# A change to a kernel

A Trainium2 kernel in raw Bass. Each change is traced through the code before it is run; then its result is given, and at the end why.

## The inputs

From the reference program:

~~~python
kernel_name = 'mk_flamingo_gated_d1_seqx_r4_2a2c68'
~~~

The reference program's inputs, by name, type and shape:

~~~text
x: float32 [4, 1024, 256]
ctx_1024: float32 [4, 77, 256]
g_xattn: float32 [1]
g_ffn: float32 [1]
L0_xattn_W_q: float32 [256, 256]
L0_xattn_b_q: float32 [256]
L0_xattn_W_k: float32 [256, 256]
L0_xattn_b_k: float32 [256]
L0_xattn_W_v: float32 [256, 256]
L0_xattn_b_v: float32 [256]
L0_xattn_W_o: float32 [256, 256]
L0_xattn_b_o: float32 [256]
L0_ffn_ln_g: float32 [256]
L0_ffn_ln_b: float32 [256]
L0_ffn_Wr: float32 [256, 7]
L0_ffn_W1: float32 [7, 256, 1024]
L0_ffn_W3: float32 [7, 256, 1024]
L0_ffn_W2: float32 [7, 1024, 256]
L0_ffn_W1s: float32 [256, 1024]
L0_ffn_W3s: float32 [256, 1024]
L0_ffn_W2s: float32 [1024, 256]
~~~

## The kernel

This version passes the check below. Parts that the changes do not touch are left out, as marked.

~~~python
from contextlib import ExitStack
import concourse.bass as bass
import concourse.mybir as mybir
F32 = mybir.dt.float32
F32R = mybir.dt.float32r
I32 = mybir.dt.int32
U32 = mybir.dt.uint32
ALU = mybir.AluOpType
ACT = mybir.ActivationFunctionType
AX = mybir.AxisListType
P = 128
B, S, D = 4, 1024, 256
SK = 77
H, DH = 16, 16
FF = 1024
E = 7
CAP = 732
EPS = 1e-5
T = B * S
N = 512
TT = N // P
NB = T // N
KD = D // P
NF = FF // P
NPAIR = H // 2
NG = 2
SLOT = 2 * DH
RT = 122
NR = CAP // RT
HALF = CAP // 2
NTT = T // P
NSL = E * NR
WCOLS = KD * FF
PIECE = 512
NPIECE = 3 * WCOLS // PIECE
# ... lines 36 to 46 stand in the diff
    def __init__(self, i, c):
        self.i, self.c = i, c
        self.n = i * 2 + c
    def at(self, n):
        return isinstance(self.n, int) and self.n == n
    def next(self):
        return Turn(self.i, 1) if self.c == 0 else Turn(self.i + 1, 0)
    def prev(self):
        return Turn(self.i, 0) if self.c == 1 else Turn(self.i - 1, 1)
def first_period(do, b):
# ... lines 57 to 68 left out
    do("transpose_x", n)
    do("maxima", b, 2)
# ... lines 71 to 76 stand in the diff
        do("scores", b, half)
    do("stack", n)
# ... lines 79 to 84 left out
    do("maxima_T", n)
    do("stack_maxima", n)
# ... lines 87 to 92 stand in the diff
    def nxt(step, *args):
        do(step, n, *args)
    def up(k):
        do("up", f, k)
# ... lines 97 to 109 stand in the diff
    up(2)
    do("project", b)
# ... lines 112 to 119 left out
    up(4)
    down(2)
    do("logits", b)
# ... lines 123 to 128 stand in the diff
    down(4)
    down(5)
    nxt("maxima", 3)
# ... lines 132 to 139 stand in the diff
    down(7)
    do("shared_out", f)
def last_period(do, b):
    f = b.prev()
    def up(n, e=f):
# ... lines 145 to 153 stand in the diff
    do("project", b)
# ... lines 155 to 161 left out
    up(5)
    do("logits", b)
# ... lines 164 to 193 stand in the diff
    def do(step, *args):
        if step in steps:
            steps[step](*args)
# ... lines 197 to 216 left out
    return p % 4 // 2
# ... lines 218 to 227 stand in the diff
    if b.at(1):
# ... lines 229 to 236 left out
class Steps:
    def __init__(self, eng, sem, base):
        self.eng, self.sem, self.base, self.k = eng, sem, base, 0
    def did(self, ins):
        self.k += 1
        ins.then_inc(self.sem, 1)
    def wait(self):
        self.eng.wait_ge(self.sem, self.base + self.k)
def build(nc, a, out):
# ... lines 246 to 248 left out
    def sb(name, shape, dt=F32):
        return ctx.enter_context(nc.sbuf_tensor(name, shape, dt))
    KB = 256
    AR = sb("split_operands", [P, 142 * KB], F32R)
    def ar(off_kb, *dims):
        n = 1
        for d in dims:
            n *= d
        v = AR[:, off_kb * KB:off_kb * KB + n]
        names = "abcd"[:len(dims)]
        if len(dims) == 1:
            return v
        return v.rearrange(f"p ({' '.join(names)}) -> p {' '.join(names)}", **dict(zip(names, dims)))
    W0 = ar(0, 2, 3, WCOLS)
    W1_ = ar(48, 2, 3, WCOLS)
# ... lines 264 to 269 left out
    hTs = [ar(130, 2, KD, N), ar(106, 2, KD, N)]
    gT = ar(114, 2, RING, N)
# ... lines 272 to 274 left out
    wrs = sb("router_split", [P, KD, 2 * E], F32R)
# ... lines 276 to 287 left out
    prob = [af(8, 2, N), af(12, 2, N), af(20, 2, N), sb("probabilities", [P, 2, N])]
# ... lines 289 to 297 left out
    stage = [af(0, WCOLS), af(8, WCOLS)]
    xg = [af(16, NR, D), af(22, NR, D)]
    ye = af(28, NR, D)
    rc = sb("recip_den", [P, N])
# ... lines 302 to 304 left out
    ctx_f = af(36, KD, B, SK)
# ... lines 306 to 313 stand in the diff
    bk = sb("bias_k", [P, KD])
    lng = sb("ln_gain", [P, KD])
    lnb = sb("ln_bias", [P, KD])
# ... lines 317 to 328 left out
    tabg = sb("gather_table", [P, NSL], I32)
    tabs = sb("scatter_table", [P, NSL], I32)
    tabw = sb("gate_table", [P, NSL])
    gidx = [sb("gather_now0", [P, NR], I32), sb("gather_now1", [P, NR], I32)]
    sidx = [sb("scatter_now0", [P, NR], I32), sb("scatter_now1", [P, NR], I32)]
    gw = [sb("gates_now0", [P, NR]), sb("gates_now1", [P, NR])]
# ... lines 335 to 371 stand in the diff
    stage_loaded = [sig["stage_loaded0"], sig["stage_loaded1"]]
    shared_loaded = [sig[f"shared_loaded{j}"] for j in range(3)]
    x_loaded = [sig["x_loaded0"], sig["x_loaded1"]]
    out_stored = [sig["out_stored0"], sig["out_stored1"]]
# ... lines 376 to 387 left out
    def matrix(e, m):
        buf = (e.c + m) % 2
        order = [(0, 0), (0, 2), (1, 1)] if buf == 0 else [(0, 1), (1, 0), (1, 2)]
        before = 16 if buf == 0 else 0
        return buf, (e.i * 3 + order.index((e.c, m)) + 1) * 16 + before
    def q_of(b):
        return hTs[0] if b.at(0) else qT
    def apart(eng):
        eng.sem_inc(sig["passed"], 1)
# ... lines 397 to 511 left out
    def _(pool):
        st = Steps(pool, sig["pool_const"], 0)
        def do(ins):
            st.did(ins)
            st.wait()
# ... lines 517 to 523 left out
        do(pool.affine_select(out=kneg, in_=kneg.bitcast(F32), compare_op=ALU.not_equal, fill=-1.0, base=0,
                              pattern=[[-1, H], [0, SK]], channel_multiplier=1))
# ... lines 526 to 528 left out
        do(pool.affine_select(out=lower[:, :], in_=mones[:, :], compare_op=ALU.is_gt, fill=0.0, base=0,
                              pattern=[[1, P]], channel_multiplier=-1))
# ... lines 531 to 573 left out
        def norm2(b):
            pool.wait_ge(sig["rstd2_ready"], b.n)
            pool.wait_ge(sig["mv2_ready"], b.n + 1)
            apart(pool)
            pool.tensor_scalar(vs[1][:, :], mv[1][:, :, 1], 1.0 + EPS, EPS * EPS, ALU.mult, ALU.add)\
# ... lines 579 to 615 stand in the diff
            for t in range(NR):
                pool.indirect_dma_start(xg[e.c][0:RT, t, :], None, zscr,
# ... lines 618 to 627 stand in the diff
            for half in range(2):
                if half == 1 and has_second_next(e):
                    pool.wait_ge(sig["xeT_ready"], (e.n + 1) * 2 * KD)
                    gather(e.next().next())
                pool.wait_ge(sig["acc_done"], T // P + (e.n * 2 + half + 1) * (NR // 2))
# ... lines 633 to 641 left out
    def _(act):
# ... lines 643 to 705 left out
        def attention_hi(b):
            act.wait_ge(sig["attn_done"], (b.n + 1) * NG)
            act.copy(q_of(b)[:, 0, 1], att[:, 1]).then_inc(sig["ah_ready"], 1)
        def transpose_z(b):
            for k in range(KD):
                act.wait_ge(sig["zT_ready"], b.n * KD + k + 1)
                act.activation(hTs[b.c][:, 0, k], bank[z_bank(b) + k][:, :], ACT.Identity, bias=lnb[:, k:k + 1],
# ... lines 713 to 719 stand in the diff
        def up(b, f):
            if f >= 1:
                hidden_hi(b, f - 1)
            act.wait_ge(sig["a_ready"], b.n * NF + f + 1)
            if f >= 2:
                act.wait_ge(sig["gmul_done"], b.n * NF + f - 1)
            act.activation(sil[f % 2], bank[2 * f % 3][:, :], ACT.Silu).then_inc(sig["sil_done"], 1)
        def last_hidden(b):
            hidden_hi(b, NF - 1)
        def split_piece(e, n):
# ... lines 730 to 734 left out
            act.copy(dst, stage[buf][:, j * PIECE:(j + 1) * PIECE]).then_inc(sig["wsplit_hi"], 1)
        def xe_hi(e, g):
            k, half = g % KD, g // KD
            ps = bank[XE_BANK[g] if e.at(0) else 7]
# ... lines 739 to 768 stand in the diff
            for n in range(2 * NF + 1):
                if n >= 1:
                    act.wait_ge(sig["gmul_done"], base + n)
                    act.copy(gT[:, 0, (n - 1) % RING, 0:HALF], gf[:, (n - 1) % 2, 0:HALF]).then_inc(sig["gh_ready"], 1)
                if n < 2 * NF:
                    act.wait_ge(sig["a_ready"], base + n + 1)
# ... lines 775 to 782 left out
    def _(dve):
# ... lines 784 to 822 left out
            st = Steps(dve, sig["dve_s1"], b.n * 7)
# ... lines 824 to 859 left out
            st = Steps(dve, sig["dve_s2"], b.n * 7)
# ... lines 861 to 877 left out
        def transpose_z(b):
            for k in range(KD):
                dve.wait_ge(sig["hl_ready"], b.n * KD + k)
                dve.wait_ge(sig["hh_ready"], b.n * KD + k + 1)
                dve.tensor_scalar(hf[:, :], bank[z_bank(b) + k][:, :], lng[:, k:k + 1], lnb[:, k:k + 1], ALU.mult, ALU.add)\
                   .then_inc(sig["hf_ready"], 1)
                dve.wait_ge(sig["hf_ready"], b.n * KD + k + 1)
                dve.tensor_tensor(hTs[b.c][:, 1, k], hf[:, :], hTs[b.c][:, 0, k].bitcast(F32), ALU.subtract)\
# ... lines 886 to 893 stand in the diff
               .then_inc(sig["gl_ready"], 1)
        def up(b, f):
            if f >= 1:
                hidden_lo(b, f - 1)
            dve.wait_ge(sig["b_ready"], b.n * NF + f + 1)
            dve.wait_ge(sig["sil_done"], b.n * NF + f + 1)
            if f >= 2:
# ... lines 901 to 906 stand in the diff
            for t in range(TT):
                dve.wait_ge(sig["acc_ready"], b.n * TT + t // 2 * 2 + 2)
# ... lines 909 to 992 stand in the diff
            ps = bank[XE_BANK[g] if e.at(0) else 7]
            dve.wait_ge(sig["xe_lo"], e.n * 4 + g)
            dve.wait_ge(sig["xe_hi"], e.n * 4 + g + 1)
            dve.tensor_scalar(hf[:, 0:HALF], ps[:, 0:HALF], lng[:, k:k + 1], lnb[:, k:k + 1], ALU.mult, ALU.add)\
               .then_inc(sig["xe_f"], 1)
# ... lines 998 to 1010 stand in the diff
            dve.tensor_copy(gw[e.c][0:RT, :], tabw[0:RT, bass.ds(e.n * NR, NR)]).then_inc(sig["gw_ready"], 1)
        def split_piece(e, n):
            m, j = n // 4, n % 4
            buf, _ = matrix(e, m)
            dve.wait_ge(sig["wsplit_hi"], e.n * NPIECE + 4 * NSTEP0 + n + 1)
            w = W1_ if e.c == 0 else W0
            cols = slice(j * PIECE, (j + 1) * PIECE)
            dve.tensor_tensor(w[:, 1, m, cols], stage[buf][:, cols], w[:, 0, m, cols].bitcast(F32), ALU.subtract)\
               .then_inc(sig["wsplit_lo"], 1)
        def y_out(e, half):
# ... lines 1021 to 1026 stand in the diff
                dve.tensor_scalar(ye[0:RT, r, :], bank[4 + t][0:RT, 0:D], gw[e.c][0:RT, r:r + 1], None, ALU.mult)\
                   .then_inc(sig["acc_done"], 1)
        def expert(e):
            base = NB * NF + e.n * 2 * NF
            dve.wait_ge(sig["acc_done"], T // P + e.n * NR)
# ... lines 1032 to 1035 left out
            for n in range(2 * NF + 1):
# ... lines 1037 to 1041 left out
                if n < 2 * NF:
# ... lines 1043 to 1045 left out
                    dve.tensor_tensor(gf[:, n % 2, 0:HALF], bank[2 * (n % 2) + 1][:, 0:HALF], sil[n % 2][:, 0:HALF],
                                      ALU.mult).then_inc(sig["gmul_done"], 1)
                if not e.at(E - 1) and n < NPIECE:
                    split_piece(e.next(), n)
                if not e.at(E - 1) and n in XT_AT:
                    xe_lo(e.next(), XT_AT.index(n))
# ... lines 1052 to 1059 stand in the diff
        def three(o, lhs, rhs, first, last):
            pe.matmul(o, lhs[0], rhs[0], start=first, stop=False)
# ... lines 1062 to 1135 left out
        def maxima_T(b):
            pe.wait_ge(sig["m_done"], (b.n + 1) * TT)
            for t in range(TT):
                mm = pe.transpose(bank[maxT_bank(b)][0:H, t * P:(t + 1) * P], mx[:, t], ident[:, :])
            mm.then_inc(sig["mT_ready"], 1)
        def pv(b, p):
            half = p // 4
            if p == 0:
                if b.at(0):
# ... lines 1145 to 1153 stand in the diff
            s = place_in_tile(p)
            for values in (True, False):
                for q in (p, p + 1):
                    for w in range(2):
                        at = column_tile(q, w)
                        mm = pe.matmul(bank[4 + 2 * half + (0 if values else 1)][at:at + SLOT, :],
# ... lines 1160 to 1177 left out
        def scores(b, half):
# ... lines 1179 to 1190 left out
            else:
# ... lines 1192 to 1199 stand in the diff
                    pe.wait_ge(sig["x1_ready"], b.n * TT + t - banks + 1)
                for k in range(KD):
                    mm = three(bank[project_bank(b, t)][:, 0:D], [q_of(b)[:, j, k, t * P:(t + 1) * P] for j in range(2)],
                               [wat[:, j, 3, k] for j in range(2)], k == 0, k == KD - 1)
                mm.then_inc(sig["oproj_ready"], 1)
        def transpose_z(b):
# ... lines 1206 to 1209 left out
            for k in range(KD):
                for t in range(TT):
                    if k == 0:
                        pe.wait_ge(sig["z_ready"], b.n * TT + t + 1)
                    mm = pe.transpose(bank[z_bank(b) + k][:, t * P:(t + 1) * P], zb[:, t, k * P:(k + 1) * P], ident[:, :])
                mm.then_inc(sig["zT_ready"], 1)
        def logits(b):
            if b.at(0):
                pe.wait_ge(sig["wr_ready"], 1)
# ... lines 1219 to 1232 stand in the diff
                pe.wait_ge(sig["wsplit_lo"], 4 * NSTEP0)
            for w, ready in ((0, sig["a_ready"]), (1, sig["b_ready"])):
                if w == 0 and f >= 2:
                    pe.wait_ge(sig["gmul_done"], b.n * NF + f - 1)
                if w == 1 and f >= 1:
                    pe.wait_ge(sig["sil_done"], b.n * NF + f)
                for k in range(KD):
                    mm = three(bank[(2 * f + w) % 3][:, :],
                               [W0[:, j, w, k * FF + f * P:k * FF + (f + 1) * P] for j in range(2)],
                               [hTs[b.c][:, j, k] for j in range(2)], k == 0, k == KD - 1)
                mm.then_inc(ready, 1)
        def down(b, f):
            pe.wait_ge(sig["gl_ready"], b.n * NF + f + 1)
            for t in range(TT):
# ... lines 1247 to 1250 left out
                pe.matmul(o, lhs[0], rhs[1], start=False, stop=False, skip_group_check=True)
# ... lines 1252 to 1283 stand in the diff
                          "logits_T": logits_T, "up": up, "down": down, "count": count, "place": place,
                          "first_tokens": first_tokens})
        def expert(e):
            base = NB * NF + e.n * 2 * NF
            w = W1_ if e.c == 0 else W0
            def down(n):
                half, f = n // NF, n % NF
# ... lines 1291 to 1344 left out
~~~

## The check

Each version is built for the chip and then run in the instruction-level simulator with its race detector on. The run must end, and the outputs must be finite and agree with the reference within bounds. A version can fail by a data race, a semaphore race, a deadlock, NaN or inf, wrong values, a read of memory that it has not written, or a refusal by the build. The simulator fills memory that was never written with NaN and refuses most reads of bytes that still belong to an earlier tile.

## Change 1, to the kernel above

~~~diff
--- before.py
+++ after.py
@@ -36,11 +36,13 @@
 RING = 4
 NCONST = 8
 NQST = 13
-XE_BANK = (1, 3, 4, 5)
+XE_BANK = (3, 4, 5, 3)
 XT_AT = (6, 8, 10, 12)
-OHB = 4
-OHV = 8
-TABLE_AT = 4
+NCHOOSE = 15
+NSLOTS = 10
+NASSIGN = 2 * TT
+NVAL = 3 * NSL
+POOL_PIECES = 8
 NSTEP0 = WCOLS // PIECE
 MAX_HEADS = ((0, 6), (6, 12), (12, 16))
 class Turn:
@@ -71,6 +73,7 @@
     do("maxima", b, 3)
     do("maxima_T", b)
     do("stack_maxima", b)
+    do("route_const")
     do("queries", n)
     do("first_scores", b)
     for half in range(2):
@@ -87,6 +90,9 @@
     do("norm2", b)
     do("transpose_z", b)
     do("first_scores", n)
+    do("logits", b)
+    do("logits_T", b)
+    do("choose", b)
     do("norm", n.next())
 def period(do, b):
     n, f = b.next(), b.prev()
@@ -97,13 +103,16 @@
     def down(k):
         do("down", f, k)
     nxt("keys")
+    if not b.at(1):
+        do("slots", f)
     do("scores", b, 0)
+    if b.at(1):
+        do("count", f)
+        do("counted", f)
+        do("slots", f)
     do("scores", b, 1)
-    if b.at(1):
-        do("logits", f)
     up(0)
-    if b.at(1):
-        do("logits_T", f)
+    do("place", f)
     do("attention_hi", b)
     up(1)
     nxt("transpose_x")
@@ -123,6 +132,7 @@
     up(5)
     do("logits_T", b)
     down(3)
+    do("choose", b)
     nxt("maxima", 1)
     up(6)
     nxt("maxima", 2)
@@ -132,8 +142,10 @@
     up(7)
     nxt("maxima_T")
     nxt("stack_maxima")
+    do("count", b)
     down(6)
     do("last_hidden", f)
+    do("counted", b)
     nxt("first_scores")
     if not b.at(NB - 2):
         do("norm", n.next())
@@ -145,9 +157,11 @@
         do("up", e, n)
     def down(n, e=f):
         do("down", e, n)
+    do("slots", f)
     do("scores", b, 0)
     do("scores", b, 1)
     up(0)
+    do("place", f)
     up(1)
     do("attention_hi", b)
     up(2)
@@ -164,30 +178,32 @@
     down(3)
     up(6)
     do("logits_T", b)
-    do("choose", 0)
+    do("choose", b)
+    do("first_pieces", 0)
     down(4)
     down(5)
     up(7)
+    do("count", b)
+    do("counted", b)
     down(6)
     do("last_hidden", f)
-    do("choose", 1)
+    do("slots", b)
+    do("first_pieces", 1)
     down(7)
     do("shared_out", f)
-    for k in range(NF):
+    up(0, b)
+    do("place", b)
+    do("table")
+    do("first_pieces", 2)
+    for k in range(1, NF):
         up(k, b)
-        if k == 0:
-            do("count")
-        if k == 1:
-            do("slots")
-        do("place", k, 0)
+        if k == NF - 1:
+            do("first_tokens", 0)
         if k >= 2:
             down(k - 2, b)
-        do("place", k, 1)
-        if k == TABLE_AT:
-            do("table")
     do("last_hidden", b)
-    do("first_tokens")
     down(NF - 2, b)
+    do("first_tokens", 1)
     down(NF - 1, b)
     do("shared_out", b)
 def token_blocks(eng, steps):
@@ -218,10 +234,10 @@
 def feature_at(h):
     p, w = h // 2, h % 2
     return h // 8 * P + column_tile(p, w) + place_in_tile(p) * DH
-def placed(k, part):
-    each = -(-2 * NTT // (2 * (TABLE_AT - 2)))
-    m = 2 * (k - 3) + part
-    return min(max(m, 0) * each, 2 * NTT), min(max(m + 1, 0) * each, 2 * NTT)
+def count_bank(b):
+    return 7 if b.at(0) else 4
+def place_bank(b):
+    return 5 if b.at(NB - 1) else 3
 def max_banks(b, t):
     if b.at(0):
         return (0, 1, 2) if t % 2 else (3, 4, 5)
@@ -306,8 +322,7 @@
     ident = sb("ident", [P, P])
     mones = sb("ones", [P, P])
     lower = sb("earlier_tokens", [P, P])
-    lgall = sb("logit_parts", [P, NTT, 2 * E])
-    lgs = sb("logits_T", [2 * E, N])
+    lgs = prob[3][0:2 * E, 0]
     tbo = af(19, D)
     bvb = af(39, D)[0:SK]
     bq = sb("bias_q", [P, KD])
@@ -335,37 +350,39 @@
     bank = [ctx.enter_context(nc.psum_tensor(f"bank{j}", [P, 512], F32)) for j in range(8)]
     kscr = nc.dram_tensor("k_scratch", (2, D, B * SK), F32).ap()
     zscr = nc.dram_tensor("z_scratch", (T, D), F32).ap()
-    at = {}
-    def rt(region_kb, *dims):
-        n = 1
-        for d in dims:
-            n *= d
-        off = at.get(region_kb, 0)
-        at[region_kb] = off + n
-        v = AF[:, region_kb * KB + off:region_kb * KB + off + n]
-        names = "abcd"[:len(dims)]
-        if len(dims) == 1:
-            return v
-        return v.rearrange(f"p ({' '.join(names)}) -> p {' '.join(names)}", **dict(zip(names, dims)))
-    r_lg, r_tmp, r_em8 = (rt(16, NTT, E) for _ in range(3))
-    r_oh = rt(16, 2, NTT, E)
-    r_tot, r_inc = (rt(16, 2 * NTT, E) for _ in range(2))
-    r_m, r_i, r_g = (rt(24, 2, NTT) for _ in range(3))
-    r_d, r_e2, r_tok = (rt(24, NTT) for _ in range(3))
-    r_pos, r_hi, r_lo, r_ge, r_ones = (rt(24, 2 * NTT) for _ in range(5))
-    r_iota = rt(24, P)
-    r_steps = rt(24, NR)
-    r_row = rc[:, 0:OHB * RT].rearrange("p (a b) -> p a b", a=OHB)
-    r_val = [rt(36, OHV, 2, NSL), rt(44, OHV, 2, NSL)]
-    assert at[16] <= 8 * KB and at[24] <= 4 * KB and at[36] <= 4 * KB
+    r_lg, r_tmp = sb("logits", [P, TT, E]), sb("route_tmp", [P, TT, E])
+    r_em8 = sb("expert_minus_8", [P, E])
+    r_oh = sb("one_hots", [P, 2, TT, E])
+    r_cum = [sb("counts_before0", [P, 2, TT, E]), sb("counts_before1", [P, 2, TT, E])]
+    r_m, r_i = sb("top_values", [P, 2, TT]), sb("top_experts", [P, 2, TT])
+    r_d, r_e2 = sb("top_difference", [P, TT]), sb("top_ratio", [P, TT])
+    r_g, r_gl = sb("gates", [P, 2, TT]), sb("gates_lo", [P, 2, TT])
+    r_gh = sb("gates_hi", [P, 2, TT], F32R)
+    r_tok = sb("token_numbers", [P, 2, TT])
+    r_inc = sb("positions_by_expert", [P, NASSIGN, E])
+    r_reach = sb("steps_reached", [P, NASSIGN, NR - 1])
+    r_pos, r_ge, r_hi, r_lo = (sb(f"slot_{n}", [P, NASSIGN]) for n in ("position", "steps", "column", "row"))
+    r_iota = sb("row_numbers", [P, P])
+    r_steps = sb("step_bounds", [P, NR - 1])
+    r_slot = sb("slot_numbers", [P, NR])
+    r_mask = sb("second_choices", [P, E, NR])
+    r_tab = sb("table_parts", [P, 2, 3, NSL])
+    def one_hot_rows(b):
+        return ar(96, NASSIGN, RT) if b.at(NB - 1) else \
+            gT[:, 0, 2:4].rearrange("p a n -> p (a n)")[:, 0:NASSIGN * RT].rearrange("p (n r) -> p n r", n=NASSIGN)
+    def one_hot_values(b):
+        return ar(100, 2, TT, 3, NSL) if b.at(NB - 1) else \
+            gT[:, 1, 2:4].rearrange("p a n -> p (a n)")[:, 0:NASSIGN * NVAL]\
+            .rearrange("p (c t k s) -> p c t k s", c=2, t=TT, k=3)
     names = """passed consts_loaded bk_loaded ctx_loaded wk_loaded wq_loaded wo_loaded stage_loaded0 stage_loaded1 shared_loaded0 shared_loaded1 shared_loaded2 x_loaded0 x_loaded1 ident_ready zeros_ready ones_ready pool_const
     tanh_done wsplit_hi wsplit_lo tbo_ready ctx_hi ctx_lo wr_hi wr_ready kps_ready k_hi k_lo k_stored vps_ready v_ready
     mv_ready rstd_pre rstd_ready xn_ready xb_ready xT_ready xh_ready xl_ready q_ready qh_ready ql_ready
     qst_loaded qst_rest_loaded kst_loaded kbd_loaded vst_ready m_ready m_done mT_ready mtr_ready
     scores_ready exp_done pv_done recip_done attn_done ah_ready al_ready oproj_ready x1_ready mv2_ready rstd2_pre rstd2_ready
-    z_ready z_stored zT_ready hh_ready hf_ready hl_ready lg_ready lgs_ready lgT_ready lg_done
+    z_ready z_stored zT_ready hh_ready hf_ready hl_ready lg_ready lgs_ready lgT_ready lg_low lg_done
     a_ready b_ready sil_done gmul_done gh_ready gl_ready acc_ready acc_done out_stored0 out_stored1
-    dve_s1 dve_s2 route_step r_onehots r_counts slots_ready rexp_done r_const tab_done oh_row oh_column oh_val oh_used
+    dve_s1 dve_s2 choose_step slot_step table_step r_onehots r_counts counts_read r_totals rexp_done gates_ready r_const
+    oh_row oh_column gate_parts oh_val placed place_added tok_next
     gather_idx gathered0 gathered1 scattered ye_free
     xeT_ready xe_hi xe_f xe_lo sidx_ready gw_ready""".split()
     sig = {n: sem(n) for n in names}
@@ -579,37 +596,49 @@
                 .then_inc(sig["rstd2_pre"], 1)
             pool.wait_ge(sig["rstd2_pre"], b.n + 1)
             pool.tensor_tensor(rstd[1][:, :], vs[1][:, :], nhalf[:, :], ALU.pow).then_inc(sig["rstd2_ready"], 1)
-        def route_const(ch):
-            if ch > 0:
-                return
-            pool.wait_ge(sig["lg_done"], NB)
-            pool.wait_ge(sig["z_stored"], 16 * NB)
-            pool.iota(r_em8, pattern=[[0, NTT], [1, E]], base=-8, channel_multiplier=0,
+        def route_const():
+            for c in range(2):
+                pool.memset(r_cum[c][:, :, :, :], 0.0).then_inc(sig["r_const"], 1)
+            pool.memset(r_tab[:, :, :, :], 0.0).then_inc(sig["r_const"], 1)
+            pool.iota(r_em8[:, :], pattern=[[1, E]], base=-8, channel_multiplier=0,
                       allow_small_or_imprecise_dtypes=True).then_inc(sig["r_const"], 1)
-            pool.iota(r_tok, pattern=[[P, NTT]], base=1, channel_multiplier=1,
+            pool.iota(r_tok[:, :, :], pattern=[[0, 2], [P, TT]], base=1, channel_multiplier=1,
                       allow_small_or_imprecise_dtypes=True).then_inc(sig["r_const"], 1)
-            pool.iota(r_iota, pattern=[[1, P]], base=0, channel_multiplier=0,
+            pool.iota(r_iota[:, :], pattern=[[1, P]], base=0, channel_multiplier=0,
                       allow_small_or_imprecise_dtypes=True).then_inc(sig["r_const"], 1)
-            pool.iota(r_steps, pattern=[[RT, NR]], base=RT, channel_multiplier=0,
+            pool.iota(r_steps[:, :], pattern=[[RT, NR - 1]], base=RT, channel_multiplier=0,
                       allow_small_or_imprecise_dtypes=True).then_inc(sig["r_const"], 1)
-            pool.memset(r_ones, 1.0).then_inc(sig["r_const"], 1)
-            for n in range(NPIECE):
+            pool.iota(r_slot[:, :], pattern=[[RT, NR]], base=0, channel_multiplier=1,
+                      allow_small_or_imprecise_dtypes=True).then_inc(sig["r_const"], 1)
+        def split_pieces(part):
+            for n in range(part * 4, min(part * 4 + 4, POOL_PIECES)):
                 m, j = n // 4, n % 4
                 cols = slice(j * PIECE, (j + 1) * PIECE)
                 pool.wait_ge(sig["wsplit_hi"], 4 * NSTEP0 + n + 1)
                 pool.tensor_tensor(W1_[:, 1, m, cols], stage[matrix(Turn(0, 0), m)[0]][:, cols],
                                    W1_[:, 0, m, cols].bitcast(F32), ALU.subtract).then_inc(sig["wsplit_lo"], 1)
-        def onehot_values():
-            pool.wait_ge(sig["slots_ready"], 1)
-            gall = r_g.rearrange("p c t -> p (c t)")
-            wide = lambda v: v.unsqueeze(2).broadcast_to([P, OHV, NSL])
-            for n in range(0, 2 * NTT, OHV):
-                v = r_val[n // OHV % 2]
-                pool.wait_ge(sig["oh_column"], n // OHV + 1)
-                pool.tensor_tensor(v[:, :, 0], v[:, :, 1], wide(r_tok[:, n % NTT:n % NTT + OHV]), ALU.mult)\
-                    .then_inc(sig["oh_val"], 1)
-                pool.wait_ge(sig["oh_val"], n // OHV * 2 + 1)
-                pool.tensor_tensor(v[:, :, 1], v[:, :, 1], wide(gall[:, n:n + OHV]), ALU.mult).then_inc(sig["oh_val"], 1)
+        def onehot_values(b):
+            wide = lambda v: v.unsqueeze(3).broadcast_to([P, 2, TT, NSL])
+            v = one_hot_values(b)
+            pool.wait_ge(sig["oh_column"], b.n + 1)
+            if b.at(0):
+                pool.wait_ge(sig["r_const"], 8)
+            pool.wait_ge(sig["tok_next"], b.n)
+            pool.tensor_tensor(v[:, :, :, 0], v[:, :, :, 2].bitcast(F32), wide(r_tok[:, :, :]), ALU.mult)\
+                .then_inc(sig["oh_val"], 1)
+            pool.wait_ge(sig["gates_ready"], b.n + 1)
+            apart(pool)
+            pool.tensor_scalar(r_gh[:, :, :], r_g[:, :, :], 1.0, None, ALU.mult).then_inc(sig["gate_parts"], 1)
+            pool.wait_ge(sig["gate_parts"], b.n * 2 + 1)
+            pool.tensor_tensor(r_gl[:, :, :], r_g[:, :, :], r_gh[:, :, :].bitcast(F32), ALU.subtract)\
+                .then_inc(sig["gate_parts"], 1)
+            pool.tensor_tensor(v[:, :, :, 1], v[:, :, :, 2].bitcast(F32), wide(r_gh[:, :, :].bitcast(F32)), ALU.mult)\
+                .then_inc(sig["oh_val"], 1)
+            pool.wait_ge(sig["gate_parts"], b.n * 2 + 2)
+            pool.wait_ge(sig["oh_val"], b.n * 3 + 2)
+            pool.tensor_tensor(v[:, :, :, 2], v[:, :, :, 2].bitcast(F32), wide(r_gl[:, :, :]), ALU.mult)\
+                .then_inc(sig["oh_val"], 1)
+            pool.tensor_scalar(r_tok[:, :, :], r_tok[:, :, :], float(N), None, ALU.add).then_inc(sig["tok_next"], 1)
         def gather(e):
             pool.wait_ge(sig["gather_idx"], e.n + 1)
             apart(pool)
@@ -618,10 +647,12 @@
                                         bass.IndirectOffsetOnAxis(ap=gidx[e.c][0:RT, t:t + 1].bitcast(U32), axis=0))\
                     .then_inc(gathered[e.c], 16)
         def first_gather():
+            pool.wait_ge(sig["z_stored"], 16 * NB)
             gather(Turn(0, 0))
             gather(Turn(0, 1))
         token_blocks(pool, {"norm": norm, "scores": attention_lo, "stack": stationary_values, "norm2": norm2,
-                            "choose": route_const, "slots": onehot_values, "table": first_gather})
+                            "route_const": route_const, "first_pieces": split_pieces, "slots": onehot_values,
+                            "table": first_gather})
         for c in range(2):
             pool.wait_ge(out_stored[c], 16 * NB // 2 + 16 * c)
         def expert(e):
@@ -713,7 +744,7 @@
                                scale=lng[:, k:k + 1]).then_inc(sig["hh_ready"], 1)
         def logits(b):
             act.wait_ge(sig["lg_ready"], b.n + 1)
-            act.copy(lgs[:, :], bank[3 if b.at(0) else 5][0:2 * E, :]).then_inc(sig["lgs_ready"], 1)
+            act.copy(lgs, bank[4 if b.at(0) else 5][0:2 * E, :]).then_inc(sig["lgs_ready"], 1)
         def hidden_hi(b, f):
             act.wait_ge(sig["gmul_done"], b.n * NF + f + 1)
             act.copy(gT[:, 0, f % RING], gf[:, f % 2]).then_inc(sig["gh_ready"], 1)
@@ -739,30 +770,25 @@
             act.wait_ge(sig["xeT_ready"], e.n * 4 + g + 1)
             act.activation(xe[e.c][:, 0, k, half * HALF:(half + 1) * HALF], ps[:, 0:HALF], ACT.Identity,
                            bias=lnb[:, k:k + 1], scale=lng[:, k:k + 1]).then_inc(sig["xe_hi"], 1)
-        def first_pieces(k):
-            for n in range(3 * k, 3 * k + 3):
+        def first_pieces(part):
+            for n in range(4 * part, 4 * part + 4):
                 split_piece(Turn(0, 0), n)
-        def choose(ch):
-            first_pieces(ch)
-        def count():
-            act.wait_ge(sig["r_onehots"], 1)
-            act.activation(r_e2, r_d, ACT.Exp).then_inc(sig["rexp_done"], 1)
-            first_pieces(2)
-        def place(k, part):
-            if k == 1 and part == 0:
-                first_pieces(3)
+        def gate_exps(b):
+            act.wait_ge(sig["r_onehots"], b.n + 1)
+            act.wait_ge(sig["gates_ready"], b.n)
+            act.activation(r_e2[:, :], r_d[:, :], ACT.Exp).then_inc(sig["rexp_done"], 1)
         def store_last(b):
             if b.at(NB - 1):
                 act.wait_ge(sig["acc_done"], NB * TT)
                 act.dma_start(out_rows[b.n], x1[b.c]).then_inc(out_stored[b.c], 16)
-        def first_tokens():
-            for g in range(4):
+        def first_tokens(half):
+            for g in range(2 * half, 2 * half + 2):
                 xe_hi(Turn(0, 0), g)
         token_blocks(act, {"project_keys": project_keys, "project_values": project_values,
                            "first_scores": first_scores, "scores": scores, "attention_hi": attention_hi,
                            "transpose_x": transpose_x, "queries": queries, "maxima_T": maxima_T,
                            "transpose_z": transpose_z, "logits": logits, "up": up, "last_hidden": last_hidden,
-                           "choose": choose, "count": count, "place": place,
+                           "slots": gate_exps, "first_pieces": first_pieces,
                            "first_tokens": first_tokens, "shared_out": store_last})
         def expert(e):
             base = NB * NF + e.n * 2 * NF
@@ -886,8 +912,11 @@
                    .then_inc(sig["hl_ready"], 1)
         def logits_T(b):
             dve.wait_ge(sig["lgT_ready"], b.n + 1)
-            dve.tensor_copy(lgall[:, bass.ds(b.n * TT, TT), :],
-                            bank[3][:, 0:64].rearrange("p (t e) -> p t e", t=TT)[:, :, 0:2 * E]).then_inc(sig["lg_done"], 1)
+            dve.wait_ge(sig["r_onehots"], b.n)
+            parts = bank[5 if b.at(0) else 3][:, 0:64].rearrange("p (t e) -> p t e", t=TT)
+            dve.tensor_copy(r_tmp[:, :, :], parts[:, :, E:2 * E]).then_inc(sig["lg_low"], 1)
+            dve.wait_ge(sig["lg_low"], b.n + 1)
+            dve.tensor_tensor(r_lg[:, :, :], parts[:, :, 0:E], r_tmp[:, :, :], ALU.add).then_inc(sig["lg_done"], 1)
         def hidden_lo(b, f):
             dve.wait_ge(sig["gh_ready"], b.n * NF + f + 1)
             dve.tensor_tensor(gT[:, 1, f % RING], gf[:, f % 2], gT[:, 0, f % RING].bitcast(F32), ALU.subtract)\
@@ -901,6 +930,7 @@
                 dve.wait_ge(sig["gl_ready"], b.n * NF + f - 1)
             dve.tensor_tensor(gf[:, f % 2], bank[(2 * f + 1) % 3][:, :], sil[f % 2], ALU.mult)\
                .then_inc(sig["gmul_done"], 1)
+            last_pieces(b, f)
         def last_hidden(b):
             hidden_lo(b, NF - 1)
         def shared_out(b):
@@ -909,84 +939,92 @@
                 dve.scalar_tensor_tensor(out=x1[b.c][:, t], in0=bank[6 + t // 2][:, t % 2 * D:t % 2 * D + D],
                                          scalar=tgf[:, 0:1], in1=x1[b.c][:, t], op0=ALU.mult, op1=ALU.add)\
                    .then_inc(sig["acc_done"], 1)
-        rst = Steps(dve, sig["route_step"], 0)
-        def do(ins):
-            rst.did(ins)
-            rst.wait()
-        def choose(ch):
+        def choose(b):
+            st = Steps(dve, sig["choose_step"], b.n * NCHOOSE)
+            def do(ins):
+                st.did(ins)
+                st.wait()
             fl = lambda v: v.rearrange("p t e -> p (t e)")
-            bc = lambda v: v.unsqueeze(2).broadcast_to([P, NTT, E])
-            if ch == 0:
-                dve.wait_ge(sig["lg_done"], NB)
-                dve.wait_ge(sig["r_const"], 5)
-                do(dve.tensor_tensor(r_lg, lgall[:, :, 0:E], lgall[:, :, E:2 * E], ALU.add))
-            else:
-                do(dve.scalar_tensor_tensor(out=fl(r_lg), in0=fl(r_oh[:, 0]), scalar=-3e38, in1=fl(r_lg),
+            bc = lambda v: v.unsqueeze(2).broadcast_to([P, TT, E])
+            em8 = r_em8[:, :].unsqueeze(1).broadcast_to([P, TT, E])
+            if b.at(0):
+                dve.wait_ge(sig["r_const"], 8)
+            dve.wait_ge(sig["lg_done"], b.n + 1)
+            dve.wait_ge(sig["r_counts"], b.n)
+            dve.wait_ge(sig["rexp_done"], b.n)
+            for c in range(2):
+                if c == 1:
+                    do(dve.scalar_tensor_tensor(out=fl(r_lg[:, :, :]), in0=fl(r_oh[:, 0]), scalar=-3e38,
+                                                in1=fl(r_lg[:, :, :]), op0=ALU.mult, op1=ALU.add))
+                do(dve.tensor_reduce(r_m[:, c], r_lg[:, :, :], AX.X, ALU.max))
+                do(dve.tensor_tensor(r_tmp[:, :, :], r_lg[:, :, :], bc(r_m[:, c]), ALU.is_equal))
+                do(dve.tensor_tensor(r_tmp[:, :, :], r_tmp[:, :, :], em8, ALU.mult))
+                do(dve.tensor_reduce(r_i[:, c], r_tmp[:, :, :], AX.X, ALU.min))
+                do(dve.tensor_tensor(r_oh[:, c], em8, bc(r_i[:, c]), ALU.is_equal))
+            st.did(dve.tensor_tensor(r_d[:, :], r_m[:, 1], r_m[:, 0], ALU.subtract))
+            now, after = r_cum[b.c], r_cum[1 - b.c]
+            for t in range(TT - 1):
+                do(dve.tensor_tensor(now[:, :, t + 1], now[:, :, t], r_oh[:, :, t], ALU.add))
+            assert st.k == NCHOOSE
+            dve.tensor_tensor(after[:, :, 0], now[:, :, TT - 1], r_oh[:, :, TT - 1], ALU.add).then_inc(sig["r_onehots"], 1)
+        def counted(b):
+            dve.wait_ge(sig["r_counts"], b.n + 1)
+            dve.tensor_tensor(r_inc[:, :, :], bank[count_bank(b)][:, 0:NASSIGN * E].rearrange("p (n e) -> p n e", e=E),
+                              r_oh.rearrange("p c t e -> p (c t) e"), ALU.mult).then_inc(sig["counts_read"], 1)
+        def slots(b):
+            st = Steps(dve, sig["slot_step"], b.n * NSLOTS)
+            def do(ins):
+                st.did(ins)
+                st.wait()
+            cols, rows = one_hot_values(b), one_hot_rows(b)
+            wide = lambda v, n: v.unsqueeze(2).broadcast_to([P, NASSIGN, n])
+            each = lambda v, n: v.unsqueeze(1).broadcast_to([P, NASSIGN, n])
+            dve.wait_ge(sig["counts_read"], b.n + 1)
+            do(dve.tensor_reduce(r_pos[:, :], r_inc[:, :, :], AX.X, ALU.add))
+            do(dve.tensor_scalar(r_pos[:, TT:], r_pos[:, TT:], -1.0, float(CAP - 1), ALU.mult, ALU.add))
+            do(dve.tensor_tensor(r_reach[:, :, :], wide(r_pos[:, :], NR - 1), each(r_steps[:, :], NR - 1), ALU.is_ge))
+            do(dve.tensor_reduce(r_ge[:, :], r_reach[:, :, :], AX.X, ALU.add))
+            do(dve.scalar_tensor_tensor(out=r_hi[:, :], in0=r_i.rearrange("p c t -> p (c t)"), scalar=float(NR),
+                                        in1=r_ge[:, :], op0=ALU.mult, op1=ALU.add))
+            do(dve.tensor_scalar(r_hi[:, :], r_hi[:, :], 8.0 * NR, None, ALU.add))
+            st.did(dve.scalar_tensor_tensor(out=r_lo[:, :], in0=r_ge[:, :], scalar=-float(RT), in1=r_pos[:, :],
                                             op0=ALU.mult, op1=ALU.add))
-            do(dve.tensor_reduce(r_m[:, ch], r_lg, AX.X, ALU.max))
-            do(dve.tensor_tensor(r_tmp, r_lg, bc(r_m[:, ch]), ALU.is_equal))
-            do(dve.tensor_tensor(r_tmp, r_tmp, r_em8, ALU.mult))
-            do(dve.tensor_reduce(r_i[:, ch], r_tmp, AX.X, ALU.min))
-            do(dve.tensor_tensor(r_oh[:, ch], r_em8, bc(r_i[:, ch]), ALU.is_equal))
-            if ch == 1:
-                dve.tensor_tensor(r_d, r_m[:, 1], r_m[:, 0], ALU.subtract).then_inc(sig["r_onehots"], 1)
-        def count():
-            dve.wait_ge(sig["rexp_done"], 1)
-            do(dve.tensor_scalar(r_d, r_e2, 1.0, None, ALU.add))
-            do(dve.reciprocal(r_g[:, 0], r_d))
+            dve.tensor_tensor(cols[:, :, :, 2].rearrange("p c t s -> p (c t) s"), each(r_iota[:, 0:NSL], NSL),
+                              wide(r_hi[:, :], NSL), ALU.is_equal).then_inc(sig["oh_column"], 1)
+            dve.wait_ge(sig["rexp_done"], b.n + 1)
+            dve.wait_ge(sig["gate_parts"], b.n * 2)
+            dve.wait_ge(sig["oh_val"], b.n * 3)
+            do(dve.tensor_scalar(r_g[:, 1], r_e2[:, :], 1.0, None, ALU.add))
+            do(dve.reciprocal(r_g[:, 0], r_g[:, 1]))
             do(dve.tensor_scalar(r_g[:, 0], r_g[:, 0], tgf[:, 0:1], None, ALU.mult))
-            do(dve.tensor_tensor(r_g[:, 1], r_g[:, 0], r_e2, ALU.mult))
-            dve.wait_ge(sig["r_counts"], 2)
-            do(dve.tensor_copy(r_tot, bank[4][:, 0:2 * NTT * E].rearrange("p (t e) -> p t e", e=E)))
-            for e in range(E):
-                rst.did(dve.tensor_tensor_scan(r_inc[:, :, e], r_ones, r_tot[:, :, e], 0.0, ALU.mult, ALU.add))
-            rst.wait()
-            do(dve.tensor_tensor(r_inc, r_inc, r_tot, ALU.subtract))
-            do(dve.tensor_tensor(r_inc, bank[3][:, 0:2 * NTT * E].rearrange("p (t e) -> p t e", e=E), r_inc, ALU.add))
-            do(dve.tensor_tensor(r_inc, r_inc, r_oh.rearrange("p c t e -> p (c t) e"), ALU.mult))
-            do(dve.tensor_reduce(r_pos, r_inc, AX.X, ALU.add))
-        def onehot_columns(m):
-            n = m * OHV
-            if n >= 2 * OHV:
-                dve.wait_ge(sig["oh_used"], n - OHV)
-            dve.tensor_tensor(r_val[m % 2][:, :, 1], r_iota[:, 0:NSL].unsqueeze(1).broadcast_to([P, OHV, NSL]),
-                              r_hi[:, n:n + OHV].unsqueeze(2).broadcast_to([P, OHV, NSL]), ALU.is_equal)\
-               .then_inc(sig["oh_column"], 1)
-        def slots():
-            reached = r_inc.rearrange("p t e -> p (t e)")[:, 0:2 * NTT * NR].rearrange("p (t k) -> p t k", k=NR)
-            do(dve.tensor_tensor(reached, r_pos.unsqueeze(2).broadcast_to([P, 2 * NTT, NR]),
-                                 r_steps.unsqueeze(1).broadcast_to([P, 2 * NTT, NR]), ALU.is_ge))
-            do(dve.tensor_reduce(r_ge, reached, AX.X, ALU.add))
-            do(dve.tensor_scalar(r_hi, r_i.rearrange("p c t -> p (c t)"), float(NR), 8.0 * NR, ALU.mult, ALU.add))
-            do(dve.tensor_tensor(r_hi, r_hi, r_ge, ALU.add))
-            do(dve.scalar_tensor_tensor(out=r_lo, in0=r_ge, scalar=-float(RT), in1=r_pos, op0=ALU.mult, op1=ALU.add))
-            do(dve.tensor_scalar(r_ge, r_pos, float(CAP), None, ALU.is_ge))
-            last = dve.scalar_tensor_tensor(out=r_lo, in0=r_ge, scalar=1e6, in1=r_lo, op0=ALU.mult, op1=ALU.add)
-            last.then_inc(sig["slots_ready"], 1)
-            dve.wait_ge(sig["slots_ready"], 1)
-            onehot_columns(0)
-            onehot_columns(1)
-        def onehot_rows(first, last):
-            for n in range(first, last):
-                if n >= OHV and n % OHV == OHB and n + OHB < 2 * NTT:
-                    onehot_columns(n // OHV + 1)
-                if n >= OHB:
-                    dve.wait_ge(sig["oh_used"], n - OHB + 1)
-                dve.tensor_scalar(r_row[:, n % OHB], r_iota[:, 0:RT], r_lo[:, n:n + 1], None, ALU.is_equal)\
-                   .then_inc(sig["oh_row"], 1)
-        def place(k, part):
-            onehot_rows(*placed(k, part))
+            dve.tensor_tensor(r_g[:, 1], r_g[:, 0], r_e2[:, :], ALU.mult).then_inc(sig["gates_ready"], 1)
+            assert st.k == NSLOTS
+            dve.tensor_tensor(rows, each(r_iota[:, 0:RT], RT), wide(r_lo[:, :], RT), ALU.is_equal)\
+               .then_inc(sig["oh_row"], 1)
+        def place(b):
+            dve.wait_ge(sig["placed"], b.n + 1)
+            dve.wait_ge(sig["place_added"], b.n)
+            tab = r_tab[0:RT].rearrange("p c k s -> p (c k s)")
+            dve.tensor_tensor(tab, bank[place_bank(b)][0:RT, 0:2 * NVAL], tab, ALU.add).then_inc(sig["place_added"], 1)
         def table():
-            dve.wait_ge(sig["oh_used"], 2 * NTT)
-            tk = r_val[0][:, 0, 0]
-            do(dve.tensor_copy(tabw[0:RT, :], bank[5][0:RT, NSL:2 * NSL]))
-            do(dve.tensor_scalar(tk[0:RT], bank[5][0:RT, 0:NSL], -1.0, None, ALU.add))
-            do(dve.tensor_scalar(tabg[0:RT, :], tk[0:RT], 0.0, None, ALU.max))
-            do(dve.tensor_scalar(r_val[0][0:RT, 0, 1], tk[0:RT], 0.0, 2.0 * T, ALU.is_lt, ALU.mult))
-            dve.tensor_tensor(tabs[0:RT, :], tk[0:RT], r_val[0][0:RT, 0, 1], ALU.add).then_inc(sig["tab_done"], 1)
-            dve.wait_ge(sig["tab_done"], 1)
+            st = Steps(dve, sig["table_step"], 0)
+            def do(ins):
+                st.did(ins)
+                st.wait()
+            dve.wait_ge(sig["r_totals"], 1)
+            do(dve.tensor_tensor(r_mask[0:RT], r_slot[0:RT].unsqueeze(1).broadcast_to([RT, E, NR]),
+                                 bank[4][0:RT, 64:64 + E].unsqueeze(2).broadcast_to([RT, E, NR]), ALU.is_ge))
+            dve.wait_ge(sig["place_added"], NB)
+            second = r_mask[0:RT].rearrange("p e r -> p (e r)").unsqueeze(1).broadcast_to([RT, 3, NSL])
+            do(dve.tensor_tensor(r_tab[0:RT, 1], r_tab[0:RT, 1], second, ALU.mult))
+            do(dve.tensor_tensor(r_tab[0:RT, 0], r_tab[0:RT, 0], r_tab[0:RT, 1], ALU.add))
+            do(dve.tensor_scalar(r_tab[0:RT, 1, 0], r_tab[0:RT, 0, 0], -1.0, None, ALU.add))
+            do(dve.tensor_scalar(tabg[0:RT, :], r_tab[0:RT, 1, 0], 0.0, None, ALU.max))
             for c in range(2):
                 dve.tensor_copy(gidx[c][0:RT, :], tabg[0:RT, c * NR:(c + 1) * NR]).then_inc(sig["gather_idx"], 1)
+            do(dve.tensor_tensor(tabw[0:RT, :], r_tab[0:RT, 0, 1], r_tab[0:RT, 0, 2], ALU.add))
+            do(dve.tensor_scalar(r_tab[0:RT, 1, 1], r_tab[0:RT, 1, 0], 0.0, 2.0 * T, ALU.is_lt, ALU.mult))
+            do(dve.tensor_tensor(tabs[0:RT, :], r_tab[0:RT, 1, 0], r_tab[0:RT, 1, 1], ALU.add))
         def xe_lo(e, g):
             k, half = g % KD, g // KD
             cols = slice(half * HALF, (half + 1) * HALF)
@@ -998,13 +1036,22 @@
             dve.wait_ge(sig["xe_f"], e.n * 4 + g + 1)
             dve.tensor_tensor(xe[e.c][:, 1, k, cols], hf[:, 0:HALF], xe[e.c][:, 0, k, cols].bitcast(F32), ALU.subtract)\
                .then_inc(sig["xe_lo"], 1)
-        def first_tokens():
-            for g in range(4):
+        def first_tokens(half):
+            for g in range(2 * half, 2 * half + 2):
                 xe_lo(Turn(0, 0), g)
+        def last_pieces(b, f):
+            if b.at(NB - 1) and 1 <= f <= NPIECE - POOL_PIECES:
+                n = POOL_PIECES + f - 1
+                m, j = n // 4, n % 4
+                cols = slice(j * PIECE, (j + 1) * PIECE)
+                dve.wait_ge(sig["wsplit_lo"], 4 * NSTEP0 + n)
+                dve.wait_ge(sig["wsplit_hi"], 4 * NSTEP0 + n + 1)
+                dve.tensor_tensor(W1_[:, 1, m, cols], stage[matrix(Turn(0, 0), m)[0]][:, cols],
+                                  W1_[:, 0, m, cols].bitcast(F32), ALU.subtract).then_inc(sig["wsplit_lo"], 1)
         token_blocks(dve, {"project_keys": project_keys, "keys_lo": keys_lo, "project_values": project_values, "norm": norm, "scores": scores, "transpose_x": transpose_x, "project": project,
                            "queries": queries, "norm2": norm2, "transpose_z": transpose_z, "logits_T": logits_T,
                            "maxima": maxima, "up": up, "last_hidden": last_hidden, "shared_out": shared_out,
-                           "choose": choose, "count": count,
+                           "choose": choose, "counted": counted,
                            "slots": slots, "place": place, "table": table, "first_tokens": first_tokens})
         def index_now(e):
             dve.tensor_copy(sidx[e.c][0:RT, :], tabs[0:RT, bass.ds(e.n * NR, NR)]).then_inc(sig["sidx_ready"], 1)
@@ -1021,6 +1068,8 @@
             if half == 0:
                 dve.wait_ge(sig["gw_ready"], e.n + 1)
                 dve.wait_ge(sig["ye_free"], e.n + 1)
+                for c in range(2):
+                    dve.wait_ge(out_stored[c], 16 * NB // 2 + 16 * c)
             for t in range(NR // 2):
                 dve.wait_ge(sig["acc_ready"], T // P + (e.n * 2 + half) * (NR // 2) + t + 1)
                 r = half * (NR // 2) + t
@@ -1052,8 +1101,6 @@
                 if n == NF + 1:
                     y_out(e, 0)
             y_out(e, 1)
-        for c in range(2):
-            dve.wait_ge(out_stored[c], 16 * NB // 2 + 16 * c)
         with_experts(dve, expert)
     @block.tensor
     def _(pe):
@@ -1145,9 +1192,14 @@
                     pe.wait_ge(sig["ones_ready"], 1)
                     pe.wait_ge(sig["ql_ready"], 2 * KD)
                 pe.wait_ge(sig["vst_ready"], (b.i + 1) * 4)
+                if b.at(1):
+                    pe.wait_ge(sig["lg_done"], 1)
+                elif not b.at(0):
+                    pe.wait_ge(sig["counts_read"], b.n)
             if p == 4:
                 if b.at(1):
                     pe.wait_ge(sig["hl_ready"], KD)
+                    pe.wait_ge(sig["counts_read"], 1)
                 elif not b.at(0):
                     pe.wait_ge(sig["acc_done"], (b.n - 1) * TT)
             pe.wait_ge(sig["exp_done"], b.n * NPAIR + p + 2)
@@ -1192,8 +1244,7 @@
                 pv(b, NPAIR - 2)
         def project(b):
             pe.wait_ge(sig["al_ready"], (b.n + 1) * KD)
-            if b.at(1):
-                pe.wait_ge(sig["lg_done"], 1)
+            pe.wait_ge(sig["place_added"], b.n)
             for t in range(TT):
                 banks = 2 if b.at(0) else 3
                 if t >= banks:
@@ -1219,14 +1270,15 @@
             pe.wait_ge(sig["hl_ready"], (b.n + 1) * KD)
             for k in range(KD):
                 for j in range(2):
-                    mm = pe.matmul(bank[3 if b.at(0) else 5][0:2 * E, :], wrs[:, k, :], hTs[b.c][:, j, k], start=(k + j == 0),
+                    mm = pe.matmul(bank[4 if b.at(0) else 5][0:2 * E, :], wrs[:, k, :], hTs[b.c][:, j, k], start=(k + j == 0),
                                    stop=(k + j == 2))
             mm.then_inc(sig["lg_ready"], 1)
         def logits_T(b):
             pe.wait_ge(sig["lgs_ready"], b.n + 1)
             apart(pe)
             for t in range(TT):
-                mm = pe.transpose(bank[3][:, 16 * t:16 * t + 2 * E], lgs[:, t * P:(t + 1) * P], ident[0:2 * E, 0:2 * E])
+                mm = pe.transpose(bank[5 if b.at(0) else 3][:, 16 * t:16 * t + 2 * E], lgs[:, t * P:(t + 1) * P],
+                                  ident[0:2 * E, 0:2 * E])
             mm.then_inc(sig["lgT_ready"], 1)
         def up(b, f):
             if b.at(0) and f == 0:
@@ -1252,32 +1304,40 @@
                 mm = pe.matmul(o, lhs[1], rhs[0], start=False, stop=(f == NF - 1), skip_group_check=True)
                 if f == NF - 1:
                     mm.then_inc(sig["acc_ready"], 1)
-        def count():
-            pe.wait_ge(sig["r_onehots"], 1)
-            oh = r_oh.rearrange("p c t e -> p (c t e)")
-            pe.matmul(bank[3][:, 0:2 * NTT * E], lower[:, :], oh, start=True, stop=True).then_inc(sig["r_counts"], 1)
-            pe.matmul(bank[4][:, 0:2 * NTT * E], mones[:, :], oh, start=True, stop=True).then_inc(sig["r_counts"], 1)
-        def place(k, part):
-            for n in range(*placed(k, part)):
-                pe.wait_ge(sig["oh_row"], n + 1)
-                pe.wait_ge(sig["oh_val"], 2 * (n // OHV + 1))
-                mm = pe.matmul(bank[5][0:RT, 0:2 * NSL], r_row[:, n % OHB],
-                               r_val[n // OHV % 2][:, n % OHV].rearrange("p a b -> p (a b)"),
-                               start=(n == 0), stop=(n == 2 * NTT - 1))
-                mm.then_inc(sig["oh_used"], 1)
+        def count(b):
+            pe.wait_ge(sig["r_onehots"], b.n + 1)
+            o = bank[count_bank(b)][:, 0:NASSIGN * E]
+            pe.matmul(o, lower[:, :], r_oh.rearrange("p c t e -> p (c t e)"), start=True, stop=False)
+            pe.matmul(o, mones[:, :], r_cum[b.c].rearrange("p c t e -> p (c t e)"), start=False, stop=True)\
+              .then_inc(sig["r_counts"], 1)
+            if b.at(NB - 1):
+                pe.matmul(bank[4][:, 64:64 + E], mones[:, :], r_cum[1 - b.c][:, 0, 0], start=True, stop=True)\
+                  .then_inc(sig["r_totals"], 1)
+        def place(b):
+            pe.wait_ge(sig["oh_row"], b.n + 1)
+            pe.wait_ge(sig["oh_val"], 3 * (b.n + 1))
+            rows, vals = one_hot_rows(b), one_hot_values(b)
+            for c in range(2):
+                for t in range(TT):
+                    mm = pe.matmul(bank[place_bank(b)][0:RT, c * NVAL:(c + 1) * NVAL], rows[:, c * TT + t],
+                                   vals[:, c, t].rearrange("p k s -> p (k s)"), start=(t == 0), stop=(t == TT - 1))
+            mm.then_inc(sig["placed"], 1)
         def xpose(e, g):
             k, half = g % KD, g // KD
             pe.wait_ge(gathered[e.c], (e.i + 1) * NR * 16)
             if not e.at(0):
                 pe.wait_ge(sig["xe_lo"], e.n * 4 + g)
+            elif g == 0:
+                pe.wait_ge(sig["place_added"], NB)
+            elif g == 3:
+                pe.wait_ge(sig["xe_lo"], 1)
             ps = bank[XE_BANK[g] if e.at(0) else 7]
             for t in range(NR // 2):
                 mm = pe.transpose(ps[:, t * RT:(t + 1) * RT], xg[e.c][0:RT, half * (NR // 2) + t, k * P:(k + 1) * P],
                                   ident[0:RT, 0:RT])
             mm.then_inc(sig["xeT_ready"], 1)
-        def first_tokens():
-            pe.wait_ge(sig["gmul_done"], NB * NF - 1)
-            for g in range(4):
+        def first_tokens(half):
+            for g in range(2 * half, 2 * half + 2):
                 xpose(Turn(0, 0), g)
         token_blocks(pe, {"project_keys": project_keys, "project_values": project_values, "transpose_x": transpose_x, "queries": queries, "maxima": maxima, "maxima_T": maxima_T,
                           "first_scores": first_scores, "scores": scores, "project": project, "transpose_z": transpose_z, "logits": logits,
~~~

### Trace

1. The diff, in order.
 - Constants: XE_BANK becomes (3, 4, 5, 3). NCHOOSE 15, NSLOTS 10, NASSIGN 8, NVAL 126 and POOL_PIECES 8 appear. OHB, OHV and TABLE_AT go.
 - Schedule: choose, count, counted, slots and place run once per token block. first_tokens splits in halves, first_pieces in thirds.
 - Banks: count_bank is 7 or 4, and place_bank is 5 or 3.
 - SBUF: lgs moves into prob[3], the routing buffers become own tensors, and the one-hots live in gT ring slots 2 and 3, or at 96 and 100 KB for block 7.
 - Semaphores: choose_step, slot_step, table_step, lg_low, counts_read, r_totals, gates_ready, gate_parts, placed, place_added and tok_next.
 - Pool: eight constants, pieces 0..7, and one_hot values in three parts.
 - ACT: lgs copy from bank 4/5, gate_exps, pieces.
 - DVE: summed logits, choose, counted, slots, place, table, last_pieces; the out_stored waits move into y_out.
 - PE: new waits in pv and project, then count, place, xpose.

2. Algorithm. First choices take positions upward. Second choices take `-1.0, float(CAP - 1)`, that is 731 − k. The old rule dropped a second choice when first_total + k ≥ 732. The mask `r_slot >= total` keeps 731 − k ≥ first_total, which is the same rule. For a first position of 732, r_ge is 5 and r_lo = 732 − 610 = 122, which matches no row in 0..121. For a second position of −1, r_lo is −1, also no match. The column is (e − 8)·6 + ge + 48 = 6e + ge, at most 41. The values agree.

3. Step counts. choose: 5 for c=0, 6 for c=1, 1 for r_d, 3 for the prefixes, total 15 = NCHOOSE. slots: 6 waited, 1 for r_lo, 3 for gates, total 10 = NSLOTS. r_lo is unwaited at k=7, but the waits to 10 cover it before `rows` reads it. r_const: 2 + 1 + 5 = 8, and both first consumers wait for 8.

4. Prefix counters. Block 0 uses r_cum[0], zeroed. `after[:, :, 0]` writes r_cum[1] for block 1. In choose(b), that write could hit PE's read in count(b−1); `dve.wait_ge(sig["r_counts"], b.n)` closes it. DVE's own read-after-write of `now[:, :, 0]` is closed by logits_T's wait on r_onehots ≥ b.n. For block 7, `now` is r_cum[1] and the totals sit in r_cum[0], which is what `r_cum[1 - b.c][:, 0, 0]` reads.

5. Gates and Pool. onehot_values(b) writes part 0 from part 2, then part 1, and waits oh_val ≥ 3b+2 before overwriting part 2 in place. r_tok is then increased by 512 after its reader has completed. r_g is rewritten only after gate_parts ≥ 2b, and r_gl is guarded by oh_val ≥ 3b through gates_ready. gate_exps waits gates_ready ≥ b before changing r_e2. All closed. Token numbers now pass through an F32R matmul; the Trainium skill does not say how many bits that keeps.

6. gT reuse. Rows need 976 of 1024 elements and values 1008 of 1024. Are slots 2 and 3 still read by the previous down(7)? DVE's shared_out waited its acc_ready before slots. Could ACT overwrite them before place has read them? hidden_hi(f, 2) waits gmul_done for f=2, and DVE issues that after place, which waited `placed`. Closed. What lived there at start-up, and at 96..104 KB for block 7, is in left-out lines.

7. lgs in prob[3]. ACT writes it after lg_ready, which PE raises after its last pv of the block. The next use of prob[3] as probabilities follows scores issued by PE after logits_T. The displayed order closes it.

8. W1 pieces. Pool does 0..3 and 4..7; part 2 is range(8, 8), empty. DVE does n = 8..11 at f = 1..4 of block 7, waiting wsplit_lo ≥ 16+n and wsplit_hi ≥ 17+n. ACT issues pieces 8..11 after up(0, b) and before up(1, b). DVE needs piece 8 after its gmul of f=1. No cycle appears.

9. place. Two groups in one bank: columns 0..125, then 126..251. The second start=True clears written bits, not data, and group 0 is already finished. `placed` is on the last matmul, and DVE waits for it. project waits place_added ≥ b.n before reusing the banks. For block 7, bank 5 is read by DVE before place_added reaches 8, and xpose g=0 waits for that.

10. xpose. g=3 reuses bank 3 and waits xe_lo ≥ 1, which follows both readers of g=0. The wait is on PE in first_tokens(1), after DVE's first_tokens(0), so there is no cycle. Bank 4 for g=1 is free, since gathering follows the DVE mask read of the totals.

11. count, ordinary blocks. Block 0 uses bank 7. Its old z contents were read before hl_ready, on which logits waited, and pv(1, 4) waits counts_read ≥ 1. Blocks 1..6 use bank 4, and pv at p=0 of the next block waits counts_read ≥ b.n. Both matmuls form one group with the increment on the second.

12. count, block 7. `count_bank(b)` gives 4. PE issues lower into bank[4][:, 0:56], then mones into the same columns `.then_inc(sig["r_counts"], 1)`. A third matmul follows at once: `pe.matmul(bank[4][:, 64:64 + E], mones[:, :], ...)` with `.then_inc(sig["r_totals"], 1)`. DVE's counted(7) does `dve.wait_ge(sig["r_counts"], b.n + 1)`, that is 8, and reads `bank[count_bank(b)][:, 0:NASSIGN * E]`, bank 4. Does anything order that read with the third matmul? r_counts reaches 8 on completion of the second matmul. r_totals is waited only in table(), which DVE reaches later. PE does not wait counts_read before the third matmul. Nothing orders them.

13. Does it matter, as the columns 0..55 and 64..70 are disjoint? The Trainium skill's PSUM page states that a TensorE write and a VectorE read of one bank and quadrant at once is a collision even at disjoint columns, and asks for guarding by bank × quadrant. Both accesses cover all 128 partitions. The surrounding code keeps that rule: shared_out waits `t // 2 * 2 + 2`, so both tiles of a bank are finished before either is read. In likely timing, DVE first finishes up(7), which needs ACT's Silu, so the third matmul may well be over before the read. That is a timing, not an ordering.

14. Bank-6/7 traffic and table. down(6) after count uses other banks. In table, the mask reads bank 4 after r_totals, and r_tab after place_added ≥ 8. Each DVE operation has at most one PSUM tensor. The buffers removed (3840 bytes for lgall and lgs) about match the roughly 3.4 KB added.

15. Weighing. Values, counts and waits close almost everywhere. The one open place is the totals matmul into bank 4 beside counted(7)'s read of bank 4, unordered by any semaphore though disjoint in bytes. If the check holds unordered same-bank accesses to be a conflict, it fails there; if only bytes or actual overlap count, the version could pass. The forecast is a PSUM bank conflict in block 7, with real doubt.

Verdict before the run: it fails with a data race (chance of passing: 47 in 100).

### Result

The version failed with a data race.

~~~text
PsumBankConflict: PSUM bank conflict (core 0): DVE READ(bank4) and the earlier PE WRITE(bank4) both use PSUM bank 4, partitions 0-31, and nothing orders them: the earlier instruction is PE instruction #2453 and engine DVE is only synchronized with PE instructions through #2452.
Prior Instruction I-7396 :  PE Matmult out=[dt.float32@bank4_set+64:[[512, 128], [1, 7]]] in=[dt.float32@counts_before0_set:[[56, 128], [1, 7]], dt.float32@ones_set:[[128, 128], [1, 128]]] start_tensor_calc=True stop_tensor_calc=True tile_size=(128, 128) tile_position=(0, 0)  update:S[r_totals]++1
Current Instruction I-3920 : DVE TensorTensor wait:S[r_counts]>=8 out=[dt.float32@positions_by_expert_set:[[56, 128], [1, 56]]] in=[dt.float32@bank4_set:[[512, 128], [1, 56]], dt.float32@one_hots_set:[[56, 128], [1, 56]]] op=AluOpType.mult  update:S[counts_read]++1
~~~

## Trying a fix

Step 12 found it. PE #2453, I-7396, writes columns 64..70 of bank 4 and increments `r_totals`; `counted(7)`, I-3920, waits only for `r_counts` >= 8, which covers PE through #2452. Waiting for `r_totals` before the read supplies the missing order.

~~~diff
--- before.py
+++ after.py
@@ -970,4 +970,6 @@
         def counted(b):
             dve.wait_ge(sig["r_counts"], b.n + 1)
+            if b.at(NB - 1):
+                dve.wait_ge(sig["r_totals"], 1)
             dve.tensor_tensor(r_inc[:, :, :], bank[count_bank(b)][:, 0:NASSIGN * E].rearrange("p (n e) -> p n e", e=E),
                               r_oh.rearrange("p c t e -> p (c t) e"), ALU.mult).then_inc(sig["counts_read"], 1)
~~~

The totals matmul is then complete before DVE reads bank 4. It stands directly after the counting pair in PE's queue and waits for nothing from `counted`, so no cycle arises, and no count changes. The later wait in `table` still holds at 1. The risk is in what the first fault hid: `table`, the last pieces, the first tokens and the reuse of regions whose definitions are left out. Their printed waits appear to close. Chance of passing: 77 in 100.

The patched version failed with a data race.

~~~text
PsumBankConflict: PSUM bank conflict (core 0): PE WRITE(bank3) and the earlier DVE READ(bank3) both use PSUM bank 3, partitions 0-31, and nothing orders them: the earlier instruction is DVE instruction #870 and engine PE is only synchronized with DVE instructions through #867. Two engines may not access one 2048-byte PSUM bank within the same 32-partition quadrant at the same time, reads included and whether or not their bytes overlap (here partitions 0-127 on DVE and 0-127 on PE): the bank is one single-ported RAM per partition and the hardware does not arbitrate. On trn2 the NEFF runs to completion and NRT reports TRAINIUM_NC_ERROR_TYPE_PSUM_COLLISION (NRT_EXEC_COMPLETED_WITH_ERR, code 1004), a colliding read can return corrupted data and a colliding Activation or DVE write is mostly dropped; measured for every pairing of a PE write, an Activation read or write and a DVE read or write in one block, clean across quadrants and across banks. Order the two with a semaphore wait, or put them on different banks. (neuron-cc's scheduler fences such pairs, in a pass concourse does not run; 
~~~

### A second try, on top of the first

The first conflict is gone; another that it hid now shows. DVE's #870 reads bank 3 and PE's write knows DVE only through #867. The cut message names no operation. Recounted, `last_hidden(7)` fits #867, `first_tokens(1)` then issues g=2 as #868 and #869, and the `tensor_scalar` of g=3 as #870. `XE_BANK = (3, 4, 5, 3)` put g=3 on bank 3, where the old tuple had g=1. `expert(0)` uses bank 3 for its second product, as `bank[2 * (n % 2) + 1]` at n=1 shows. PE's own lines are left out; likely it waits there only for the first half's tokens, `xe_lo` >= 2. PE must know g=3's read finished. A wait for `xe_lo` >= 2 * KD at the expert's start supplies that, covers g=2's bank 5 too, and leaves block 7's `down` undelayed.

~~~diff
--- before.py
+++ after.py
@@ -1348,4 +1348,5 @@
         def expert(e):
             base = NB * NF + e.n * 2 * NF
+            pe.wait_ge(sig["xe_lo"], 2 * KD)
             w = W1_ if e.c == 0 else W0
             def down(n):
~~~

The fourth `xe_lo` increment follows DVE's read in g=3, and DVE had waited for ACT's read too. PE has already issued all four transposes, so the wait needs nothing that comes later in PE's queue. In later experts the constant 4 is already reached, and DVE's further increments are ordered after those counted. The remaining risk is in the left-out expert lines, or a further fault behind this one. Chance of passing: 84 in 100.

The patched version passed the check.

The runs confirm that each wait removed its conflict. The pass shows that the write to bank 3 comes after the start of PE's `expert`. Which of its left-out lines writes there, what PE already waited for in them, and the counts #867 to #870 stay inferred. The patched version was not run on a chip. Both waits are cures. The second orders somewhat more than bank 3 needs: expert 0's products at n=0, of which `bank[2 * (n % 2) + 1]` puts the second on bank 1, now also follow the splits of g=2 and g=3. It was not run without the first wait.

## Why change 1 failed

The deciding rule is in the messages, most fully in the second, and on the PSUM page of the Trainium skill: the accesses of two engines must be ordered by bank and quadrant, and disjoint columns (here 0..55 against 64..70) do not help. In the kernel before the change, DVE waited `r_counts` >= 2, which covered both count matmuls.

The second fault falls under the same rule: a bank given to a later step must be free of that step's reads before its next user writes. The old `XE_BANK` kept bank 3 for g=1. Its split belongs to the first half of the tokens, which expert 0 needs first; likely the wait for that half, in left-out lines, also freed the bank. With g=3 on bank 3 that wait no longer covers its last reader.

A chip would be at risk too: by that page, accesses that overlap in time raise `PSUM_COLLISION` and mostly return wrong data to the reader. No run shows whether either pair overlaps in time.

The trace in hindsight. Steps 12 and 13 decided the first fault, and both hold. The result settles step 15's doubt: the checker objects to a missing order in one bank, not only to shared bytes or overlap in time. Step 15's "The one open place" is false, as the second conflict shows: step 10 followed bank 3 from g=0 to g=3 and not on to the bank's next writer, the expert. Step 6 left the start-up contents of the ring and of 96 to 104 KB to left-out lines, step 7 relied on schedule order for `prob[3]`, whose indexing by `scores` is left out, and step 11 on the left-out `z_bank`. Step 5 left the F32R precision of token numbers open; the patched version passes with those lines unchanged, which settles it for the simulator only.

To carry over. When a change adds a matmul behind one whose semaphore releases a VectorE or ScalarE access, or moves a step to another PSUM bank, check that each wait covers the other engine's last access to that bank and quadrant, even at disjoint columns, and follow the bank on to its next writer.
